# A change to a kernel

A Trainium2 kernel in raw Bass. Each change is traced through the code before it is run; then its result is given, and at the end why.

## The inputs

The reference program's inputs, by name, type and shape:

~~~text
L0_attn_x: float32 [8, 256, 128]
L0_attn_W_q: float32 [128, 128]
L0_attn_W_k: float32 [128, 128]
L0_attn_W_v: float32 [128, 128]
L0_attn_W_o: float32 [128, 128]
L0_ffn_gate_w: float32 [8, 128]
L0_ffn_shared_gate: float32 [256, 128]
L0_ffn_shared_up: float32 [256, 128]
L0_ffn_shared_down: float32 [128, 256]
L0_ffn_r_gate: float32 [8, 256, 128]
L0_ffn_r_up: float32 [8, 256, 128]
L0_ffn_r_down: float32 [8, 128, 256]
~~~

## The kernel

This version passes the check below. Parts that the changes do not touch are left out, as marked.

~~~python
from contextlib import ExitStack
import concourse.bass as bass
from concourse import mybir
from concourse.alu_op_type import AluOpType as ALU
import numpy as np
ACT = mybir.ActivationFunctionType
AX = mybir.AxisListType
F32 = mybir.dt.float32
BF16 = mybir.dt.bfloat16
I32 = mybir.dt.int32
U32 = mybir.dt.uint32
P = 128
D = 128
B, L = 8, 256
H, DH = 16, 8
F = 256
E = 8
N = B * L
TILES = N // P
CHUNK = 4
CHUNKS = TILES // CHUNK
SLOT_TILES = TILES + E - 1
FIRST = (4, 12)
STEP = [(slice(0, f), slice(f, TILES)) for f in FIRST]
BEFORE_RSTD = 3
HELD = 4
SURE = FIRST[1] - (E - 1)
LOADS = [(0, 2), (2, SURE), (SURE, 8), (8, 12), (12, 16), (16, 20), (20, SLOT_TILES)]
HOME = [f + E - 1 for f in FIRST]
PIECES = [(0, 2), (2, 4), (4, 8), (8, 12), (12, 14), (14, TILES)]
LOAD_OF = [k for k, (j0, j1) in enumerate(LOADS) for j in range(j0, j1)]
ROW = D + 1
EPS = 1e-5
KROWS = 64
MCOL = 6 * DH
QUADS = H // 4
def build(nc, x_in, wqkv_in, wo_in, wgate_in, shgu_in, shdn_in, rgu_in, rdn_in, tab_in, tabb_in, out):
    ctx = ExitStack()
    with ctx:
        def sb(name, shape, dt):
            return ctx.enter_context(nc.sbuf_tensor(name, shape, dt))
        def sem(name):
            return ctx.enter_context(nc.semaphore(name))
        def sems(name, n):
            return [sem(f"{name}{i}") for i in range(n)]
# ... lines 46 to 111 left out
        xs_dram = nc.dram_tensor("xs_sorted", (SLOT_TILES * P, ROW), F32, kind="Internal").ap()
        xs_slots = xs_dram.rearrange("(j p) d -> p j d", p=P)
        y_dram = nc.dram_tensor("y_by_token", (N + SLOT_TILES * P, D), F32, kind="Internal").ap()
# ... lines 115 to 134 left out
        bank = [ctx.enter_context(nc.psum_tensor(f"bank{i}", [P, 512], F32)) for i in range(8)]
# ... lines 136 to 140 left out
        def logits_of(n, b):
            s = STEP[n][b]
            return logits_bank[n][b][:, 0:(s.stop - s.start) * E]
        def turned_bank(n, c):
            return bank[2 * n + c % 2]
# ... lines 146 to 149 left out
        ln_stats, ln_rstd, xn_ready = sem("ln_stats"), sem("ln_rstd"), sem("xn_ready")
        xT_filled, xT_copied = sem("xT_filled"), sem("xT_copied")
        lg_filled = sem("lg_filled")
        top_ready, tanh_ready, score_ready, onehot_ready = (sem(n) for n in ("top_ready", "tanh_ready", "score_ready", "onehot_ready"))
# ... lines 154 to 174 left out
            def __init__(self, eng, s):
                self.eng, self.s, self.n = eng, s, 0
            def note(self, ins):
                ins.then_inc(self.s, 1)
                self.n += 1
            def link(self, ins):
                ins.then_inc(self.s, 1)
                self.n += 1
                self.eng.wait_ge(self.s, self.n)
        HH = H // 2
        AHEAD = 5
        def part_at(u, t, q, rows):
            return parts[u][:, t, :, q, :, rows]
        def by_half(a_):
            return a_.rearrange("p (f h d) -> p f h d", f=2, d=DH)
        class Turn:
            def __init__(self, i):
                self.i, self.u, self.v = i, i % 2, 1 - i % 2
                has = lambda k: 0 <= i + k < B
                self.e, self.m, self.pr, self.nx, self.nx2, self.f = (has(k) for k in (0, 1, 2, 3, 4, -1))
            def unit(self, n):
                k = n + H - HH + AHEAD
                b, half, k = (self.i + k // H, k % H // HH, k % HH)
                return (b, half, k) if 0 <= b < B else None
            def early(self, late):
                c = self.i - late - (B - CHUNKS)
                return c if 0 <= c < CHUNKS - 1 else None
        def work_of(name):
            return work[uses.index(name) % 2]
        def st_bank(i, h):
            return (H * i + h) % 3
        def attention(turn):
            for i in range(-2, B + 1):
                turn(Turn(i))
        def routed(turn):
            for j in range(-1, SLOT_TILES + 1):
                turn(j, j % 2, lambda d, j=j: 0 <= j + d < SLOT_TILES)
# ... lines 212 to 214 left out
            def turn_rows(b, half, t):
                u, s = b % 2, slice(t * P, (t + 1) * P)
                sp.wait_ge(part3, 2 * b + t + 1)
                if b >= 2:
                    sp.wait_ge(st_filled, H * (b - 2) + HH * (half + 1))
                sp.dma_start_transpose(
                    qkT[u][:, half, :, :, s].rearrange("p q r s -> p (q r) s"),
                    parts[u][:, t, half].rearrange("p q h c -> p (q h c)")).then_inc(qk_turned[half][u], 16)
            def attention_rows(batches):
                for b in batches:
                    for half in range(2):
                        for t in range(2):
                            turn_rows(b, half, t)
# ... lines 228 to 276 left out
            def ffn_rstd(n, c):
                pool.wait_ge(ln_stats, n * CHUNKS + c + 1)
                s = slice(c * CHUNK, (c + 1) * CHUNK)
                st.link(g.tensor_scalar_add(rstd[:, s], meanvar[:, s, 1], EPS))
                g.tensor_tensor(rstd[:, s], rstd[:, s], neghalf[:, s], ALU.pow).then_inc(ln_rstd, 1)
            def scatter(n, b, tiles):
                pool.wait_ge(slot_ready, 2 * n + b + 1)
                pool.wait_ge(slots_cleared, 16 * (n + 1))
                first = STEP[n][b].start
                done = sum(STEP[m][b].stop - STEP[m][b].start for m in range(n))
                for i in tiles:
                    pool.wait_ge(xs_ready[b], done + i - first + 1)
                    g.indirect_dma_start(
                        xs_dram, bass.IndirectOffsetOnAxis(ap=slot[:, i:i + 1], axis=0), xs[:, i, :], None,
                        bounds_check=SLOT_TILES * P - 1, oob_is_err=False).then_inc(scattered[b], 16)
            def scatter_results(n):
                for j in range(SLOT_TILES):
                    pool.wait_ge(xg_loaded[LOAD_OF[j]], 16 * (n + 1))
                    pool.wait_ge(ys_ready, n * SLOT_TILES + j + 1)
                    g.indirect_dma_start(
                        y_dram, bass.IndirectOffsetOnAxis(ap=xg[:, j, D:ROW].bitcast(U32), axis=0), ys[:, j, :], None,
                        bounds_check=N + SLOT_TILES * P - 1, oob_is_err=False).then_inc(y_scattered[int(j >= HOME[n])], 16)
                    if n == 0:
                        beside_routed(j)
# ... lines 301 to 316 left out
                def split_max(b, half):
                    w, h0 = b % 2, half * HH
                    pool.wait_ge(s_reduced, H * b + HH * half + HH)
                    m = negmax[:, w, :, h0:h0 + HH]
                    mc = [parts[w][:, :, half, 0, :, MCOL + k] for k in range(3)]
                    st.link(g.tensor_copy(mc[0], m))
                    st.link(g.tensor_tensor(mrem[:], m, mc[0], ALU.subtract))
                    st.link(g.tensor_copy(mc[1], mrem[:]))
                    g.tensor_tensor(mc[2], mrem[:], mc[1], ALU.subtract).then_inc(m_split, 1)
                def clear_max_parts():
                    pool.wait_ge(filled["mb"], i + 1)
                    for t in range(2):
                        g.memset(part_at(u, t, 0, slice(MCOL, MCOL + 3)), 0.0)
                def rotate(t):
                    pool.wait_ge(roped, 2 * (i + 2) + t + 1)
                    g.tensor_tensor(rot[:, t, :], rc[:, t, :], rs[:, t, :], ALU.add).then_inc(rotated, 1)
                def remainder(t):
                    pool.wait_ge(part1, 2 * (i + 2) + t + 1)
                    for q in range(2):
                        cols = slice(q * D, (q + 1) * D)
                        ins = g.tensor_tensor(by_half(rem[:, t, cols]), by_half(rot[:, t, cols]), part_at(u, t, q, slice(2 * DH, 3 * DH)), ALU.subtract)
                    ins.then_inc(rem_ready, 1)
                def third(t):
                    pool.wait_ge(part2, 2 * (i + 2) + t + 1)
                    for q, at in ((0, 3), (1, 0)):
                        ins = g.tensor_tensor(
                            part_at(u, t, q, slice(at * DH, (at + 1) * DH)), by_half(rem[:, t, q * D:(q + 1) * D]),
                            part_at(u, t, q, slice(5 * DH, 6 * DH)), ALU.subtract)
                    ins.then_inc(part3, 1)
                def values(t):
                    vs = vstage[:, v, t, :].rearrange("p (f s g d) -> p f s g d", f=2, s=2, g=4)
                    vd = vx[v][:, t].rearrange("p (f s g) c -> p f s g c", f=2, s=2)
                    for k in range(2):
                        ins = g.tensor_copy(vd[:, :, k, :, k * DH:(k + 1) * DH], vs[:, :, k])
                    if t == 1:
                        ins.then_inc(vx_ready, 1)
                def inverse_std():
                    pool.wait_ge(a_stats, i + 4)
                    st.link(g.tensor_scalar_add(rstd2[:, v, :], meanvar2[:, v, :, 1], EPS))
                    g.tensor_tensor(rstd2[:, v, :], rstd2[:, v, :], neghalf[:, 0:2], ALU.pow).then_inc(a_rstd, 1)
                def normalise_rows(t):
                    pool.wait_ge(a_rstd, i + 4)
                    g.tensor_scalar(xn2[:, v, t, :], x[:, 2 * (i + 3) + t, :], meanvar2[:, v, t, 0:1], rstd2[:, v, t:t + 1],
                                    ALU.subtract, ALU.mult).then_inc(a_xn, 1)
                def spread_values():
                    pool.wait_ge(emptied["qkv1"], i + 2)
                    if i >= 1:
                        pool.wait_ge(pv_done, 8 * i)
                    values(0)
                    values(1)
# ... lines 367 to 410 left out
            def beside_routed(j):
                if j == 13:
                    turn(Turn(-3), "deviation")
                if j == 15:
                    turn(Turn(-2), "deviation")
# ... lines 416 to 423 left out
        def _(act):
            a = nc.scalar
            def copy_chunk(n, c):
                act.wait_ge(xT_filled, n * CHUNKS + c + 1)
                a.copy(xnT[:, c * 512:(c + 1) * 512], turned_bank(n, c)[:]).then_inc(xT_copied, 1)
            def tanh(n, b):
                act.wait_ge(top_ready, 2 * n + b + 1)
                a.activation(tanh_half[:, STEP[n][b]], top[:, STEP[n][b]], ACT.Tanh, scale=0.5).then_inc(tanh_ready, 1)
            def scale(n, b, tiles):
                act.wait_ge(score_ready, 2 * n + b + 1)
                for i in tiles:
                    a.activation(xs[:, i, 0:D], xn[:, i, :], ACT.Copy, scale=score[:, i:i + 1]).then_inc(xs_ready[b], 1)
            def silu(n, c):
                act.wait_ge(sg_filled, n * CHUNKS + c + 1)
                if n * CHUNKS + c:
                    act.wait_ge(sh_ready, n * CHUNKS + c)
                for k in range(2):
                    ins = a.activation(sgate[:, k, :], gate_bank[k][:], ACT.Silu)
                    ins.then_inc(ssilu, 1)
# ... lines 443 to 449 left out
                    scale(n, 0, range(FIRST[0]))
                    tanh(n, 1)
                    silu(n, 0)
                    scale(n, 1, range(FIRST[0], 10))
                    silu(n, 1)
                    scale(n, 1, range(10, TILES))
                    silu(n, 2)
                else:
                    scale(n, 0, range(HELD, FIRST[1]))
                    silu(n, 1)
                    copy_chunk(n, CHUNKS - 1)
                    tanh(n, 1)
                    silu(n, 2)
                    scale(n, 1, range(FIRST[1], TILES))
                silu(n, 3)
                r = n * SLOT_TILES
                def copy_gT(j):
                    act.wait_ge(gT_filled, r + j + 1)
                    a.copy(xgT[:, j % 2, :], gT_bank[j % 2][:, 0:P]).then_inc(gT_copied, 1)
                def turn(j, u, has):
                    if has(1):
                        act.wait_ge(gu_filled, r + j + 2)
                        if r + j + 1 >= 2:
                            act.wait_ge(rh_ready, r + j)
                        a.activation(rsg[:, 1 - u, :], gu_bank[1 - u][:, 0:F], ACT.Silu).then_inc(rsilu, 1)
                    if has(3):
                        copy_gT(j + 3)
                    if has(0):
                        act.wait_ge(hT_filled, r + j + 1)
                        if r + j >= 2:
                            act.wait_ge(ry_filled, r + j - 1)
                        a.copy(rhT[:, u, :, :].rearrange("p k s -> p (k s)"), hT_bank[:, 0:2 * P]).then_inc(hT_copied, 1)
                    if n == 0 and j >= 21 and j < 23:
                        attention_turn(Turn(-2), j - 21)
                copy_gT(0)
                copy_gT(1)
                routed(turn)
            def attention_turn(T, piece=None):
                i, u, v = T.i, T.u, T.v
                def exponentials(h):
                    act.wait_ge(st_filled, 16 * i + h + 1)
                    if i >= 1 or h >= 8:
                        act.wait_ge(pv_done, 8 * i + h // 2 - 3)
                    a.activation(probs[:, h % 8, :], stbank[st_bank(i, h)][:], ACT.Exp, scale=float(DH) ** -0.5).then_inc(exp_done, 1)
                def copy_queries(name):
                    w, seq, half = (u, i, 1) if name == "mb" else (v, i + 1, 0)
                    act.wait_ge(filled[name], seq + 1)
                    a.copy(qkT[w][:, half, 0].rearrange("p r s -> p (r s)"), work_of(name)[:].bitcast(BF16)).then_inc(emptied[name], 1)
                def part(t, rows, src, into, ready, done):
                    act.wait_ge(ready, 2 * (i + 2) + t + 1)
                    if ready is rotated and i >= 0:
                        act.wait_ge(filled["mb"], i + 1)
                    for q in range(2):
                        part_of = by_half(src[:, t, q * D:(q + 1) * D])
                        dst = part_at(u, t, q, slice(0, MCOL)).rearrange("p f h (s d) -> p f h s d", s=6)[:, :, :, into[q], :]
                        ins = a.copy(dst, part_of.unsqueeze(3).to_broadcast([P, 2, HH, rows, DH]))
                    ins.then_inc(done, 1)
                def copy_turned():
                    act.wait_ge(filled["xT"], i + 4)
                    a.copy(xnT2[:, v, :], work_of("xT")[:, 0:L]).then_inc(emptied["xT"], 1)
                first = lambda t: part(t, 3, rot, (slice(0, 6, 2), slice(1, 4)), rotated, part1)
                second = lambda t: part(t, 2, rem, (slice(1, 6, 4), slice(4, 6)), rem_ready, part2)
                if piece is not None:
                    first(piece)
                    return
                if i == -2:
                    second(0)
                    second(1)
                    copy_turned()
                    return
                for n in range(H):
                    if T.e:
                        exponentials(n)
                    if i == -1 and n == 10:
                        a.activation(table_use[:, 1:2], neghalf[:, 0:1], ACT.Exp)
                    if n == 2 and T.f:
                        act.wait_ge(pv_done, 8 * i)
                        a.copy(pvs[:].rearrange("p f s -> p (f s)"), pvbank[:]).then_inc(pv_copied, 1)
                    if i == B and n == 4:
                        silu(1, 0)
                    if n == 4 and T.pr:
                        first(0)
                    if n == 6 and T.pr:
                        first(1)
                    if n == 7 and T.pr:
                        second(0)
                    if n == (8 if i == -1 else 9) and T.pr:
                        second(1)
                    if n == 8 and T.f:
                        act.wait_ge(filled["oT"], i)
                        a.copy(oT[:], work_of("oT")[:, 0:L]).then_inc(emptied["oT"], 1)
                    if n == 12 and T.m:
                        copy_queries("ma")
                    if n == 13 and T.nx and i >= 0:
                        copy_turned()
                    if i == B - 1 and n == 13:
                        tanh(1, 0)
                    if i == B and n == 0:
                        a.activation(table_use[:, 2:3], neghalf[:, 0:1], ACT.Silu)
                        scale(1, 0, range(HELD))
            act.wait_ge(consts_set, 2)
            a.activation(table_use[:, 0:1], neghalf[:, 0:1], ACT.Silu)
            for u in range(2):
                a.copy(parts[u][:].bitcast(F32).rearrange("p t f q h c -> p (t f q h c)"), zero[:].to_broadcast([P, 2048])).then_inc(buffers_cleared, 1)
            ffn(0)
            attention(attention_turn)
            ffn(1)
        @block.vector
        def _(dve):
            v_ = nc.vector
            st = Steps(dve, dve_step)
            def normalise(o_, x_, mv, r_):
                return v_.tensor_scalar(o_, x_, mv, r_, ALU.subtract, ALU.mult)
            def moments(n, c):
                if n == 0:
                    dve.wait_ge(x_loaded[c], 16)
                else:
                    dve.wait_ge(emptied["wo"], 2 * c + 2)
                for i in range(c * CHUNK, (c + 1) * CHUNK):
                    ins = v_.bn_stats(stats[:, i, :], x[:, i, :])
                st.link(ins)
                for i in range(c * CHUNK, (c + 1) * CHUNK):
                    ins = v_.bn_aggr(meanvar[:, i, :], stats[:, i, :])
                ins.then_inc(ln_stats, 1)
            def normalise_chunk(n, c):
                dve.wait_ge(ln_rstd, n * CHUNKS + c + 1)
                for i in range(c * CHUNK, (c + 1) * CHUNK):
                    ins = normalise(xn[:, i, :], x[:, i, :], meanvar[:, i, 0:1], rstd[:, i:i + 1])
                    ins.then_inc(xn_ready, 1)
            def copy_chunk(n, c):
                dve.wait_ge(xT_filled, n * CHUNKS + c + 1)
                v_.tensor_copy(xnT[:, c * 512:(c + 1) * 512], turned_bank(n, c)[:]).then_inc(xT_copied, 1)
            def choose(n, b):
                s = STEP[n][b]
                w = s.stop - s.start
                dve.wait_ge(lg_filled, 2 * n + b + 1)
                lg = logits_of(n, b).rearrange("p (i e) -> p i e", e=E)
                lg_all = lambda a_: a_[:, s].unsqueeze(2).to_broadcast([P, w, E])
                v_.tensor_reduce(top[:, s], lg, AX.X, ALU.max).then_inc(top_ready, 1)
                dve.wait_ge(top_ready, 2 * n + b + 1)
                st.link(v_.tensor_tensor(is_top[:, s, :], lg, lg_all(top), ALU.is_equal))
                em8 = eminus8.unsqueeze(1).to_broadcast([P, w, E])
                st.link(v_.tensor_tensor(is_top[:, s, :], is_top[:, s, :], em8, ALU.mult))
                st.link(v_.tensor_reduce(first_top[:, s], is_top[:, s, :], AX.X, ALU.min))
                st.link(v_.tensor_tensor(onehot[:, s, :], em8, lg_all(first_top), ALU.is_equal))
                v_.tensor_copy(onehotb[:, s, :], onehot[:, s, :]).then_inc(onehot_ready, 1)
            def weigh(n, b):
                s = STEP[n][b]
                dve.wait_ge(tanh_ready, 2 * n + b + 1)
                v_.tensor_scalar(score[:, s], tanh_half[:, s], 0.5, 0.5, ALU.mult, ALU.add).then_inc(score_ready, 1)
            def place(n, b):
                s = STEP[n][b]
                w = s.stop - s.start
                by_tile = lambda a_: a_.unsqueeze(1).to_broadcast([P, w, E])
                by_e = lambda a_, k: a_.unsqueeze(1).to_broadcast([P, E, k])
                flat = lambda a_: a_.rearrange("p s e -> p (s e)")
                dve.wait_ge(rank_filled, 2 * n + b + 1)
                ranks = rank.rearrange("p (i e) -> p i e", e=E)
                if b == 0:
                    count = ranks[:, FIRST[n], :].unsqueeze(1).unsqueeze(3).to_broadcast([P, 2, E, 16])
                    st.link(v_.tensor_tensor(over[:], count, limits.unsqueeze(2).to_broadcast([P, 2, E, 16]), ALU.is_ge))
                    st.link(v_.tensor_reduce(pages[:, 1:3, :], over[:], AX.X, ALU.add))
                    st.note(v_.tensor_tensor(moved[:, 0, :, E:2 * E], pages_to_start[:, :, E:2 * E], by_e(pages[:, 1, :], E), ALU.mult))
                    st.link(v_.tensor_tensor(moved[:, 1], pages_to_start, by_e(flat(pages[:, 1:3, :]), 2 * E), ALU.mult))
                    st.link(v_.tensor_reduce(starts[:, 1:3, :], moved[:], AX.X, ALU.add))
                    st.note(v_.scalar_tensor_tensor(out=limit[:, 1:3, :], in0=pages[:, 1:3, :], scalar=float(P), in1=starts[:, 1:3, :], op0=ALU.mult, op1=ALU.add))
                else:
                    count = ranks[:, TILES, :].unsqueeze(2).to_broadcast([P, E, 16])
                    st.link(v_.tensor_tensor(over[:, 0], count, limits[:, 1, :].unsqueeze(1).to_broadcast([P, E, 16]), ALU.is_ge))
                    st.link(v_.tensor_reduce(pages[:, 3, :], over[:, 0], AX.X, ALU.add))
                    st.link(v_.tensor_tensor(moved[:, 1], pages_to_start, by_e(flat(pages[:, 2:4, :]), 2 * E), ALU.mult))
                    st.link(v_.tensor_reduce(starts[:, 3, :], moved[:, 1], AX.X, ALU.add))
                    st.note(v_.scalar_tensor_tensor(out=limit[:, 3, :], in0=pages[:, 3, :], scalar=float(P), in1=starts[:, 3, :], op0=ALU.mult, op1=ALU.add))
                lo = 1 + b
                st.note(v_.tensor_tensor(further[:], starts[:, lo + 1, :], starts[:, lo, :], ALU.subtract))
                st.link(v_.tensor_tensor(slot8[:, s, :], ranks[:, s, :], by_tile(starts[:, lo, :]), ALU.add))
                st.link(v_.tensor_tensor(past[:, s, :], slot8[:, s, :], by_tile(limit[:, lo, :]), ALU.is_ge))
                st.link(v_.tensor_tensor(past[:, s, :], past[:, s, :], by_tile(further[:]), ALU.mult))
                st.link(v_.tensor_tensor(slot8[:, s, :], slot8[:, s, :], past[:, s, :], ALU.add))
                st.link(v_.tensor_tensor(slot8[:, s, :], slot8[:, s, :], onehot[:, s, :], ALU.mult))
                st.link(v_.tensor_reduce(slotf[:, s], slot8[:, s, :], AX.X, ALU.add))
                v_.tensor_copy(slot[:, s], slotf[:, s]).then_inc(slot_ready, 1)
            def find_experts(n):
                st.link(v_.tensor_tensor(ended[:], flat_limit.unsqueeze(1).to_broadcast([1, SLOT_TILES, 3 * E]),
                                         tile_row[0:1, :].unsqueeze(2).to_broadcast([1, SLOT_TILES, 3 * E]), ALU.is_le))
                st.link(v_.tensor_reduce(expertf[:], ended[:], AX.X, ALU.add))
                st.link(v_.tensor_copy(expert[:], expertf[:]))
                v_.tensor_scalar(expert[:], expert[:], E - 1, None, ALU.bitwise_and).then_inc(expert_ready, 1)
            flat_limit = limit[0:1, 1:4, :].rearrange("p s e -> p (s e)")
            def shared_hidden(n, c):
                k0 = n * CHUNKS + c
                dve.wait_ge(ssilu, 2 * k0 + 2)
                if k0 >= 2:
                    dve.wait_ge(sy_filled, k0 - 1)
                for k in range(2):
                    dve.wait_ge(su_filled, 2 * k0 + k + 1)
                    ins = v_.tensor_tensor(sh[:, c % 2, k, :], sgate[:, k, :], up_bank[k][:], ALU.mult)
                ins.then_inc(sh_ready, 1)
            def ffn(n):
                def shared_add(c):
                    dve.wait_ge(sy_filled, n * CHUNKS + c + 1)
                    s = slice(c * CHUNK, (c + 1) * CHUNK)
                    xc = x[:, s, :].rearrange("p i d -> p (i d)")
                    v_.scalar_tensor_tensor(out=xc, in0=down_bank[:], scalar=0.5, in1=xc, op0=ALU.mult, op1=ALU.add).then_inc(sy_added, 1)
# ... lines 654 to 685 left out
                def turn(j, u, has):
                    if has(1):
                        dve.wait_ge(rsilu, r + j + 2)
                        if r + j >= 1:
                            dve.wait_ge(hT_filled, r + j)
                        v_.tensor_tensor(rh[:, 1 - u, :], rsg[:, 1 - u, :], gu_bank[1 - u][:, F:2 * F], ALU.mult).then_inc(rh_ready, 1)
                    if has(-1):
                        dve.wait_ge(ry_filled, r + j)
                        v_.tensor_copy(ys[:, j - 1, :], ry_bank[:, 0:D]).then_inc(ys_ready, 1)
                    if n == 0:
                        beside_routed(j)
# ... lines 697 to 700 left out
            def add_experts(n, k):
                i0, i1 = PIECES[k]
                if i0 == 0:
                    dve.wait_ge(sy_added, CHUNKS * (n + 1))
                dve.wait_ge(y_loaded[k], 16 * (n + 1))
                v_.scalar_tensor_tensor(out=x[:, i0:i1, :], in0=yg[:, i0:i1, :], scalar=0.5, in1=x[:, i0:i1, :],
                                        op0=ALU.mult, op1=ALU.add).then_inc(ffn_added, i1 - i0)
            def turn(T, piece=None):
                i, u, v = T.i, T.u, T.v
                def copy_queries(name):
                    w, seq, half = (u, i, 1) if name == "mb" else (v, i + 1, 0)
                    dve.wait_ge(filled[name], seq + 1)
                    v_.tensor_copy(qkT[w][:, half, 0].rearrange("p r s -> p (r s)"), work_of(name)[:].bitcast(BF16)).then_inc(emptied[name], 1)
                def maxima(b, half, k):
                    w, h0 = b % 2, half * HH
                    dve.wait_ge(s_filled, H * b + HH * half + k + 1)
                    v_.tensor_reduce(negmax[:, w, :, h0 + k], sbank[(h0 + k) % 2][:].rearrange("p (t s) -> p t s", t=2),
                                     AX.X, ALU.max, negate=True).then_inc(s_reduced, 1)
# ... lines 719 to 734 left out
                        dve.wait_ge(vx_ready, i + 1)
                    v_.tensor_copy(vstage[:, u, t, :], bk[:, 2 * D:3 * D]).then_inc(emptied[name], 1)
                def tile(t, w=1):
                    return x[:, bass.ds(t, w), :].rearrange("p a d -> p (a d)")
                def moments_of(k, w):
                    dve.wait_ge(ffn_added, 2 * (i + k) + 2)
                    for t in range(2):
                        ins = v_.bn_stats(stats2[:, t, :], tile(2 * (i + k) + t))
                    st.link(ins)
                    for t in range(2):
                        ins = v_.bn_aggr(meanvar2[:, w, t, :], stats2[:, t, :])
                    ins.then_inc(a_stats, 1)
                def divide():
                    dve.wait_ge(filled["back"], i)
                    bk = work_of("back")[:]
                    st.link(v_.reciprocal(rden[:], bk.rearrange("p (x c) -> p x c", x=16)[:, :, 16:18]))
                    bk = bk.rearrange("p (x g c) -> p x g c", x=4, g=4)
                    ov = oatt[:].rearrange("p t (f s g d) -> p (t f) s g d", f=2, s=2, g=4)
                    rv = rden[:].rearrange("p (x g) s -> p x g s", x=4)
                    for k in range(2):
                        ins = v_.tensor_tensor(ov[:, :, k], bk[:, :, :, k * DH:(k + 1) * DH],
                                               rv[:, :, :, k].unsqueeze(3).to_broadcast([P, 4, 4, DH]), ALU.mult)
                    ins.then_inc(emptied["back"], 1)
                def normalise_batch():
                    dve.wait_ge(a_rstd, i + 4)
                    for t in range(2):
                        ins = normalise(xn2[:, v, t, :], tile(2 * (i + 3) + t), meanvar2[:, v, t, 0:1], rstd2[:, v, t:t + 1])
                        ins.then_inc(a_xn, 1)
                def add_attention():
                    dve.wait_ge(filled["wo"], i)
                    v_.tensor_tensor(tile(2 * (i - 1), 2), work_of("wo")[:, 0:L], tile(2 * (i - 1), 2), ALU.add).then_inc(emptied["wo"], 1)
                def copy_turned():
                    dve.wait_ge(filled["xT"], i + 4)
                    v_.tensor_copy(xnT2[:, v, :], work_of("xT")[:, 0:L]).then_inc(emptied["xT"], 1)
                if piece == "rows":
                    add_experts(0, i + 3)
                    moments_of(3, v)
                    return
                if piece == "normalise":
                    normalise_batch()
                    return
                if piece == "turned":
                    copy_turned()
                    return
                def rotate(t):
                    dve.wait_ge(roped, t + 1)
                    v_.tensor_tensor(rot[:, t, :], rc[:, t, :], rs[:, t, :], ALU.add).then_inc(rotated, 1)
                def remainder(t):
                    dve.wait_ge(part1, t + 1)
                    for q in range(2):
                        cols = slice(q * D, (q + 1) * D)
                        ins = v_.tensor_tensor(by_half(rem[:, t, cols]), by_half(rot[:, t, cols]), part_at(u, t, q, slice(2 * DH, 3 * DH)), ALU.subtract)
                    ins.then_inc(rem_ready, 1)
                def third(t):
                    dve.wait_ge(part2, t + 1)
                    for q, at in ((0, 3), (1, 0)):
                        ins = v_.tensor_tensor(
                            part_at(u, t, q, slice(at * DH, (at + 1) * DH)), by_half(rem[:, t, q * D:(q + 1) * D]),
                            part_at(u, t, q, slice(5 * DH, 6 * DH)), ALU.subtract)
                    ins.then_inc(part3, 1)
                if piece == "rope":
                    rope(0)
                    return
                if piece == "rotate":
                    rotate(0)
                    rope(1)
                    return
                if piece == "rotate on":
                    rotate(1)
                    return
                if piece == "remainder":
                    remainder(0)
                    return
                if i == -2:
                    remainder(1)
                    third(0)
                    third(1)
                    return
                if i == -1:
                    rope(0)
                    rope(1)
                for n in range(H):
                    if T.unit(n):
                        maxima(*T.unit(n))
                    if i == 0 and n == 9:
                        add_experts(0, 3)
                    if n == 13 and 0 <= i <= 1:
                        add_experts(0, i + 4)
                    if n == (4 if i == B - 1 else 10) and T.early(1) is not None:
                        normalise_chunk(1, T.early(1))
                    if i == B - 1 and n == 4:
                        copy_chunk(1, 0)
                        copy_chunk(1, 1)
                    if i == B - 1 and n == 6:
                        copy_chunk(1, 2)
                    if i == B - 1 and n == 11:
                        choose(1, 0)
                    if i == B - 1 and n == 14:
                        weigh(1, 0)
                        place(1, 0)
                    if n == 15 and T.early(0) is not None:
                        moments(1, T.early(0))
                    if i == -1 and n == 10:
                        add_experts(0, 2)
                        moments_of(3, v)
                    if n == 2 and T.pr and i >= 0:
                        rope(0)
                    if n == 4 and T.pr and i >= 0:
                        rope(1)
                    if n == (4 if i == B else 7) and T.f:
                        divide()
                    if i == B and n == 5:
                        shared_hidden(1, 0)
                    if n == 5 and T.e:
                        copy_queries("mb")
                    if n == 12 and T.f:
                        add_attention()
                    if n == 15 and i == -1:
                        copy_turned()
                    if n == 15 and T.nx2:
                        moments_of(4, u)
            def beside_routed(j):
                if j == 15:
                    turn(Turn(-3), "rows")
                if j == 16:
                    turn(Turn(-2), "rows")
                if j == 17:
                    turn(Turn(-3), "normalise")
                if j == 18:
                    turn(Turn(-3), "turned")
                if j == 19:
                    turn(Turn(-2), "rope")
                if j == 20:
                    turn(Turn(-2), "rotate")
                if j == 21:
                    turn(Turn(-2), "rotate on")
                    turn(Turn(-2), "normalise")
                if j == 22:
                    turn(Turn(-2), "remainder")
            st.note(v_.memset(moved[:, 0, :, 0:E], 0.0))
            st.link(v_.memset(xg[:], 0.0))
            moments(0, 0)
            dve.wait_ge(tab_loaded, 32)
            v_.tensor_copy(xg[:, :, D].bitcast(I32), spare_no).then_inc(slots_set, 1)
            v_.tensor_copy(spare[:], spare_no)
            v_.tensor_copy(xs[:, :, D].bitcast(I32), token_no)
            ffn(0)
            attention(turn)
            ffn(1)
        @block.tensor
        def _(pe):
            t_ = nc.tensor
            def mm(o_, l, r, start=True, stop=True, **k):
                return t_.matmul(o_, l, r, start=start, stop=stop, **k)
            def turn_chunk(n, c):
                pe.wait_ge(xn_ready, (n * CHUNKS + c + 1) * CHUNK)
                if c >= 2:
                    pe.wait_ge(xT_copied, n * CHUNKS + c - 1)
                for i in range(CHUNK):
                    ins = t_.transpose(turned_bank(n, c)[:, i * P:(i + 1) * P], xn[:, c * CHUNK + i, :], ident)
                ins.then_inc(xT_filled, 1)
            def logits(n, c):
                if n == 0 and c == 0:
                    pe.wait_ge(gate_loaded, 16)
                pe.wait_ge(xT_copied, n * CHUNKS + c + 1)
                b = int(c * CHUNK >= FIRST[n])
                for i in range(c * CHUNK, (c + 1) * CHUNK):
                    at = (i - STEP[n][b].start) * E
                    ins = mm(logits_of(n, b)[:, at:at + E], xnT[:, i * P:(i + 1) * P], wgate[:])
                if (c + 1) * CHUNK == STEP[n][b].stop:
                    ins.then_inc(lg_filled, 1)
            def count(n, b):
                pe.wait_ge(onehot_ready, 2 * n + b + 1)
                if b:
                    pe.wait_ge(slot_ready, 2 * n + 1)
                oh = onehotb[:]
                s = STEP[n][b]
                mm(rank[:, s.start * E:s.stop * E], upper, oh[:, s, :].rearrange("p i e -> p (i e)"), start=(b == 0), stop=False, skip_group_check=True)
                for i in range(s.start, s.stop):
                    w = TILES - i
                    ins = mm(rank[:, (i + 1) * E:].rearrange("p (i e) -> p i e", e=E), onesb,
                             oh[:, i:i + 1, :].to_broadcast([P, w, E]), start=False, stop=(i == s.stop - 1), skip_group_check=True)
                ins.then_inc(rank_filled, 1)
            def shared_gate(n, c, halves=range(2)):
                k0 = n * CHUNKS + c
                if k0:
                    pe.wait_ge(ssilu, 2 * k0)
                for k in halves:
                    ins = mm(gate_bank[k][:], shgu[:, k * P:(k + 1) * P], xnT[:, c * 512:(c + 1) * 512])
                if k:
                    ins.then_inc(sg_filled, 1)
            def shared_up(n, c):
                k0 = n * CHUNKS + c
                if k0:
                    pe.wait_ge(sh_ready, k0)
                for k in range(2):
                    mm(up_bank[k][:], shgu[:, F + k * P:F + (k + 1) * P], xnT[:, c * 512:(c + 1) * 512]).then_inc(su_filled, 1)
            def shared_down(n, c):
                k0 = n * CHUNKS + c
                pe.wait_ge(sh_ready, k0 + 1)
                if k0:
                    pe.wait_ge(sy_added, k0)
                for i in range(CHUNK):
                    for k in range(2):
                        ins = mm(down_bank[:, i * P:(i + 1) * P], sh[:, c % 2, k, i * P:(i + 1) * P], shdn[:, k, :],
                                 start=(k == 0), stop=(k == 1))
                ins.then_inc(sy_filled, 1)
            def ffn(n):
                if n == 0:
                    pe.wait_ge(tab_loaded, 32)
                    turn_chunk(n, 0)
                    logits(n, 0)
                    turn_chunk(n, 1)
                    logits(n, 1)
                    count(n, 0)
                    turn_chunk(n, 2)
                    turn_chunk(n, 3)
                    logits(n, 2)
                    logits(n, 3)
                    pe.wait_ge(shw_loaded, 32)
                    shared_gate(n, 0, [0])
                    count(n, 1)
                    shared_gate(n, 0, [1])
                    shared_up(n, 0)
                    shared_gate(n, 1)
                    shared_up(n, 1)
                    shared_down(n, 0)
                    shared_gate(n, 2)
                else:
                    shared_gate(n, 1)
                    shared_up(n, 1)
                    pe.wait_ge(emptied["wo"], B)
                    shared_down(n, 0)
                    turn_chunk(n, CHUNKS - 1)
                    logits(n, CHUNKS - 1)
                    shared_down(n, 1)
                    count(n, 1)
                    shared_gate(n, 2)
                shared_up(n, 2)
                if n == 0:
                    shared_down(n, 1)
                shared_gate(n, 3)
                shared_up(n, 3)
                shared_down(n, 2)
                pe.wait_ge(expert_ready, n + 1)
                pe.load(expert_regs, expert[0:1, :])
                experts = [t_.snap(r_, min_val=0, max_val=E - 1) for r_ in expert_regs]
                shared_down(n, 3)
                r = n * SLOT_TILES
                if n == 0:
                    pe.wait_ge(rw_loaded, 32)
                def turn_g(j):
                    if j < 2 or LOAD_OF[j] != LOAD_OF[j - 1]:
                        pe.wait_ge(xg_loaded[LOAD_OF[j]], 16 * (n + 1))
                    if r + j >= 2:
                        pe.wait_ge(gT_copied, r + j - 1)
                    t_.transpose(gT_bank[j % 2][:, 0:P], xg[:, j, 0:D], ident).then_inc(gT_filled, 1)
                def turn(j, u, has):
                    if has(1):
                        pe.wait_ge(gT_copied, r + j + 2)
# ... lines 995 to 1023 left out
            def attention_turn(T, piece=None):
                i, u, v = T.i, T.u, T.v
                def work_bank(name):
                    at = uses.index(name)
                    for back in range(2, 3 * len(uses), 2):
                        before_ = uses[(at - back) % len(uses)]
                        seq = i - (back - at + len(uses) - 1) // len(uses) + lag[before_]
                        if 0 <= seq < B:
                            pe.wait_ge(emptied[before_], seq + 1)
                            break
                    return work_of(name)
                def turn_parts(name):
                    w, half = (u, 1) if name == "mb" else (v, 0)
                    to = work_bank(name)[:].bitcast(BF16)
                    for pair in range(4):
                        for t in range(2):
                            at = (2 * pair + t) * P
                            ins = t_.transpose(to[:, at:at + P], parts[w][:, t, half, 0, 2 * pair:2 * pair + 2, :].rearrange("p a c -> p (a c)"), identb)
                    ins.then_inc(filled[name], 1)
                def scores(b, half, k):
                    at = H * b + HH * half + k
                    if k == 0:
                        pe.wait_ge(qk_turned[half][b % 2], 32 * (b // 2 + 1))
                    if at >= 2:
                        pe.wait_ge(s_reduced, at - 1)
                def score_part(b, half, k, t):
                    rows, at = slice(k % 2 * KROWS, (k % 2 + 1) * KROWS), H * b + HH * half + k
                    ins = mm(sbank[at % 2][:, t * L:(t + 1) * L], qkT[b % 2][rows, half, 0, k // 2, t * P:(t + 1) * P], qkT[b % 2][rows, half, 1, k // 2, :])
                    if t:
                        ins.then_inc(s_filled, 1)
                def scores_t(h):
                    if h % HH == 0:
                        pe.wait_ge(emptied[("ma", "mb")[h // HH]], i + 1)
                    if H * i + h >= 3:
                        pe.wait_ge(exp_done, H * i + h - 2)
                def score_t_part(h, k):
                    rows, half, r = slice(h % 2 * KROWS, (h % 2 + 1) * KROWS), h // HH, h % HH // 2
                    ins = mm(stbank[st_bank(i, h)][:, k * L:(k + 1) * L], qkT[u][rows, half, 1, r, k * P:(k + 1) * P], qkT[u][rows, half, 0, r, :])
                    if k:
                        ins.then_inc(st_filled, 1)
                def values(b, m):
                    if m == 0:
                        pe.wait_ge(vx_ready, b + 1)
                        if b >= 1:
                            pe.wait_ge(pv_copied, b)
                    pe.wait_ge(exp_done, H * b + 2 * m + 2)
                    f_, s2 = m // 4, m // 2 % 2
                    for c in range(2):
                        for h in (2 * m, 2 * m + 1):
                            g = h % 4
                            ins = mm(pvbank[32 * g:32 * g + 32, f_ * L:(f_ + 1) * L], vx[b % 2][:, c, h, :],
                                     probs[:, h % 8, c * L:(c + 1) * L], start=(s2 == 0 and c == 0), stop=(s2 == 1 and c == 1))
                    ins.then_inc(pv_done, 1)
                def project(t):
                    w = work_bank(f"qkv{t}")
                    if t == 0:
                        pe.wait_ge(emptied["xT"], i + 3)
                    mm(w[:, 0:3 * D], xnT2[:, u, t * P:(t + 1) * P], wqkv[:]).then_inc(filled[f"qkv{t}"], 1)
                def turn_back():
                    w = work_bank("back")
                    pe.wait_ge(pv_copied, i)
                    for c in range(4):
                        ins = t_.transpose(w[:, c * P:(c + 1) * P], pvs[:, c % 2, (c // 2) * P:(c // 2 + 1) * P], ident)
                    ins.then_inc(filled["back"], 1)
                def turn_out():
                    w = work_bank("oT")
                    pe.wait_ge(emptied["back"], i)
                    for t in range(2):
                        ins = t_.transpose(w[:, t * P:(t + 1) * P], oatt[:, t, :], ident)
                    ins.then_inc(filled["oT"], 1)
                def project_out():
                    w = work_bank("wo")
                    pe.wait_ge(emptied["oT"], i)
                    for t in range(2):
                        ins = mm(w[:, t * P:(t + 1) * P], oT[:, t * P:(t + 1) * P], wo[:])
                    ins.then_inc(filled["wo"], 1)
                def turn_normalised():
                    w = work_bank("xT")
                    pe.wait_ge(a_xn, 2 * (i + 3) + 2)
                    for t in range(2):
                        ins = t_.transpose(w[:, t * P:(t + 1) * P], xn2[:, v, t, :], ident)
                    ins.then_inc(filled["xT"], 1)
                if piece == "rows":
                    turn_normalised()
                    return
                if piece == "project":
                    project(0)
                    project(1)
                    return
                if i == -2:
                    turn_normalised()
                    return
                if i == -1:
                    project(0)
                    project(1)
                for n in range(H):
                    unit = T.unit(n)
                    if unit:
                        scores(*unit)
                        score_part(*unit, 0)
                    if T.e:
                        scores_t(n)
                        score_t_part(n, 0)
                    if unit:
                        score_part(*unit, 1)
                    if T.e:
                        score_t_part(n, 1)
                    if i == B - 1 and n == 4:
                        for c in range(2):
                            pe.wait_ge(s_reduced, H * B)
                            turn_chunk(1, c)
                    if i == B - 1 and n == 7:
                        turn_chunk(1, 2)
                    if i == B - 1 and n in (8, 10, 11):
                        logits(1, (8, 10, 11).index(n))
                    if i == B - 1 and n == 14:
                        count(1, 0)
                    if i == B and n == 4:
                        pe.wait_ge(exp_done, H * B)
                        shared_gate(1, 0)
                    if i == B and n == 6:
                        pe.wait_ge(pv_copied, B)
                        shared_up(1, 0)
                    if n in (0, 2) and T.f:
                        values(i - 1, 6 + n // 2)
                    if n in (1, 3) and T.pr and i >= 0:
                        project(n // 2)
                    if n == 5 and T.e:
                        pe.wait_ge(m_split, 2 * i + 2)
                        turn_parts("mb")
                    if n == 6 and T.e:
                        values(i, 0)
                    if n in (6, 8, 10, 12, 14) and T.e:
                        values(i, n // 2 - 2)
                    if n == (4 if i == B else 7) and T.f:
                        turn_back()
                    if n == 9 and T.f:
                        turn_out()
                    if n == 11 and T.f:
                        project_out()
                    if n == 13 and T.m:
                        pe.wait_ge(m_split, 2 * (i + 1) + 1)
                        turn_parts("ma")
                    if n == (15 if i == -1 else 14) and T.nx:
                        turn_normalised()
            expert_regs = [pe.alloc_register(f"expert{k}") for k in range(SLOT_TILES)]
            ffn(0)
            for s_ in (gT_copied, rh_ready, hT_copied, ys_ready):
                pe.wait_ge(s_, SLOT_TILES)
            attention(attention_turn)
            ffn(1)
TAB_COLS = P + 4 * DH + 4 * E + 2 * E * E + E + SLOT_TILES + TILES + SLOT_TILES
TABB_COLS = 3 * P
def tables():
    f = np.float32
    freqs = np.exp((-np.log(10000.0)).astype(f) * np.arange(0, DH, 2, dtype=f) / f(DH)).astype(f)
    angle = (np.arange(L, dtype=f)[:, None] * freqs).astype(f)
    by_tile = lambda a: a.reshape(2, P, DH).transpose(1, 0, 2).reshape(P, 2 * DH)
    cos = by_tile(np.repeat(np.cos(angle), 2, axis=1))
    sin = by_tile(np.stack([-np.sin(angle), np.sin(angle)], axis=-1))
    row = lambda a: np.tile(np.asarray(a, f).reshape(1, -1), (P, 1))
    ones = np.ones((E, E))
    tab = np.concatenate([np.eye(P, dtype=f), cos, sin, row([np.arange(1, 17) * P, np.arange(16) * P + 1]),
                          row(P * np.concatenate([np.triu(ones, 1), np.tril(ones, -1)], axis=1)), row(np.arange(E) - E),
                          row(np.arange(SLOT_TILES) * P), np.arange(N, dtype=f).reshape(P, TILES), N + np.arange(SLOT_TILES * P, dtype=f).reshape(-1, P).T], axis=1)
    tabb = np.concatenate([np.eye(P), np.triu(np.ones((P, P)), 1), np.ones((P, P))], axis=1)
    return np.ascontiguousarray(tab, f), tabb
def kernel(L0_attn_x, L0_attn_W_q, L0_attn_W_k, L0_attn_W_v, L0_attn_W_o, L0_ffn_gate_w, L0_ffn_shared_gate,
           L0_ffn_shared_up, L0_ffn_shared_down, L0_ffn_r_gate, L0_ffn_r_up, L0_ffn_r_down):
    import ml_dtypes
    import concourse.bacc as bacc
    from concourse.bass_utils import run_bass_kernel_spmd as run
    tab, tabb = tables()
    cols = lambda *a: np.concatenate([np.transpose(w) for w in a], axis=1)
    two = np.concatenate([np.transpose(L0_ffn_r_gate, (2, 0, 1)), np.transpose(L0_ffn_r_up, (2, 0, 1))], axis=2)
    arrays = {
        "x": np.reshape(np.transpose(np.reshape(L0_attn_x, (TILES, P, D)), (1, 0, 2)), (P, TILES * D)),
        "wqkv": cols(L0_attn_W_q, L0_attn_W_k, L0_attn_W_v),
        "wo": np.transpose(L0_attn_W_o),
        "wgate": np.transpose(L0_ffn_gate_w),
        "shgu": cols(L0_ffn_shared_gate, L0_ffn_shared_up),
        "shdn": np.transpose(np.reshape(np.transpose(L0_ffn_shared_down), (2, P, D)), (1, 0, 2)),
        "rgu": np.reshape(two, (D, E * 2 * F)),
        "rdn": np.reshape(np.transpose(np.reshape(L0_ffn_r_down, (E, D, 2, P)), (3, 0, 2, 1)), (P, E * 2 * D)),
        "tab": tab,
        "tabb": tabb.astype(ml_dtypes.bfloat16),
    }
    arrays = {k: np.ascontiguousarray(v) for k, v in arrays.items()}
    nc = bacc.Bacc("TRN2", target_bir_lowering=False, num_devices=1)
    aps = [nc.dram_tensor("in_" + k, v.shape, mybir.dt.from_np(v.dtype), kind="ExternalInput").ap() for k, v in arrays.items()]
    out = nc.dram_tensor("out_x", (P, TILES * D), F32, kind="ExternalOutput").ap()
    build(nc, *aps, out)
    r = run(nc, [{"in_" + k: v for k, v in arrays.items()}], core_ids=[0])
    return np.reshape(np.transpose(np.reshape(r.results[0]["out_x"], (P, TILES, D)), (1, 0, 2)), (B, L, D))
~~~

## The check

Each version is built for the chip and then run in the instruction-level simulator with its race detector on. The run must end, and the outputs must be finite and agree with the reference within bounds. A version can fail by a data race, a semaphore race, a deadlock, NaN or inf, wrong values, a read of memory that it has not written, or a refusal by the build. The simulator fills memory that was never written with NaN and refuses most reads of bytes that still belong to an earlier tile.

## Change 1, to the kernel above

~~~diff
--- before.py
+++ after.py
@@ -542,7 +542,7 @@
                         copy_queries("ma")
                     if n == 13 and T.nx and i >= 0:
                         copy_turned()
-                    if i == B - 1 and n == 13:
+                    if i == B - 1 and n == 11:
                         tanh(1, 0)
                     if i == B and n == 0:
                         a.activation(table_use[:, 2:3], neghalf[:, 0:1], ACT.Silu)
@@ -827,9 +827,9 @@
                         copy_chunk(1, 1)
                     if i == B - 1 and n == 6:
                         copy_chunk(1, 2)
-                    if i == B - 1 and n == 11:
+                    if i == B - 1 and n == 9:
                         choose(1, 0)
-                    if i == B - 1 and n == 14:
+                    if i == B - 1 and n == 13:
                         weigh(1, 0)
                         place(1, 0)
                     if n == 15 and T.early(0) is not None:
@@ -896,7 +896,7 @@
             def logits(n, c):
                 if n == 0 and c == 0:
                     pe.wait_ge(gate_loaded, 16)
-                pe.wait_ge(xT_copied, n * CHUNKS + c + 1)
+                pe.wait_ge(xT_copied, n * CHUNKS + c + 1 + (n == 1 and c == 0))
                 b = int(c * CHUNK >= FIRST[n])
                 for i in range(c * CHUNK, (c + 1) * CHUNK):
                     at = (i - STEP[n][b].start) * E
@@ -1132,11 +1132,11 @@
                         for c in range(2):
                             pe.wait_ge(s_reduced, H * B)
                             turn_chunk(1, c)
-                    if i == B - 1 and n == 7:
+                    if i == B - 1 and n == 6:
                         turn_chunk(1, 2)
-                    if i == B - 1 and n in (8, 10, 11):
-                        logits(1, (8, 10, 11).index(n))
-                    if i == B - 1 and n == 14:
+                    if i == B - 1 and n in (7, 8, 9):
+                        logits(1, n - 7)
+                    if i == B - 1 and n == 13:
                         count(1, 0)
                     if i == B and n == 4:
                         pe.wait_ge(exp_done, H * B)
~~~

### Trace

1. The diff, in order.
 - ACT: `tanh(1, 0)` moves from n=13 to n=11 of turn i=7; touches top, tanh_half, top_ready, tanh_ready.
 - DVE: `choose(1, 0)` moves n=11 to 9; `weigh` and `place` move 14 to 13. Touches the logits bank, onehot, rank, score, slot.
 - PE `logits`: the xT_copied target rises by 1 for n=1, c=0.
 - PE: `turn_chunk(1, 2)` moves 7 to 6 (bank 2); `logits(1, 0..2)` move from 8, 10, 11 to 7, 8, 9; `count(1, 0)` moves 14 to 13.

2. Semaphore values. For n=1, `n * CHUNKS + c + 1` gives 5, 6, 7; the added term makes it 6, 6, 7. On DVE `copy_chunk(1, 0)` and `(1, 1)` at n=4 raise xT_copied to 5 and 6, and `copy_chunk(1, 2)` at n=6 raises it to 7. One engine makes these increments, in order; ACT's copy of chunk 3 comes only in `ffn(1)`. For n=0 the term is False, so those targets stay the same.

3. Can PE n=6 block for ever? `turn_chunk(1, 2)` waits xn_ready 28 and xT_copied 5. Both come from DVE n=4: `T.early(1)` at i=7 is 7-1-4=2, so chunk 2 is normalised first, then chunks 0 and 1 are copied. DVE n=4 waits ln_rstd 7 and xT_filled 5 and 6; the latter come from PE n=4. The Pool line order is partly left out. Of the printed Pool waits, those on filled["mb"], pv_done and s_reduced reach at most 8 (PE n=5), 56 (PE n=2) and 128 for such a turn. None needs `values(7, 0)`, which now follows the moved transpose within PE n=6. No cycle is visible.

4. Does the earlier transpose overwrite bank 2 too soon? `turned_bank(1, 2)` is bank[2], last holding chunk 0. Target 4+2-1=5 means that copy has completed. Closed.

5. Why does logits(1, 0) need 6 now? The lines defining logits_bank are left out. If that bank is bank 3, chunk 1's DVE read must finish before PE writes there: the Trainium skill's PSUM page says a bank shared by two engines at once is a collision even at different columns. Formerly, `scores_t(8)` at PE n=8 waited emptied["mb"] 8, made by DVE n=5 after both copies, so order was inherited. At n=7 that wait is still ahead, and target 6 replaces it exactly.

6. What if the logits were in bank 2? PE at the old n=8 would then have written it with nothing ordering the n=6 copy of chunk 2 before, so the old code would have had the conflict. The stbank, work and pv banks stay in attention use through these steps. Bank 3 is the consistent reading, though not a printed line.

7. Logits to choose. c=2 ends at tile 12 = STEP[1][0].stop, so lg_filled goes 2 to 3 at PE n=9; `choose(1, 0)` waits for 3. DVE first passes n=7 `divide`, needing filled["back"] 7 from PE n=7, where `turn_back` follows `logits(1, 0)`, whose copies were at DVE n=4. PE n=8 needs emptied["mb"], DVE n=5. PE n=9 needs 7, DVE n=6. All sources precede their waits. `turn_out` then finds emptied["back"] made before choose.

8. ACT n=11. `tanh` waits top_ready 3, the first result of choose at DVE n=9, which needs PE n=9. PE there needs exp_done 112+9-2=119, so exponential 6. ACT n=8's oT copy waits filled["oT"] 7, from `turn_out` at PE n=9, and PE n=9 needs nothing beyond exponential 6. Exponentials 8 to 11 need pv_done 57 to 58, from PE n=6. No cycle.

9. Count and place. PE n=13 waits onehot_ready 3, from choose; `scores_t(13)` needs exp_done 123, exponential 10, ahead of the tanh. DVE n=13 waits tanh_ready 3 and rank_filled 3; both exist or follow from earlier positions. DVE n=12 needs filled["wo"] 7, PE n=11, not blocked by the move.

10. Does count(1, 0) hit a live bank? rank must survive until `count(1, 1)`, past `turn_chunk(1, 3)` filling bank 3, so bank 2 fits; its definition is left out. onehot_ready comes after the chunk 2 copy and the logits reads on DVE, covering either turned bank. The attention scores in these banks ended at s_reduced 128, awaited at PE n=4.

11. Overwritten SBUF: tanh_half, score, onehotb and slot were last used by the first ffn; the top_ready, tanh_ready and rank_filled waits are still in force, and choose still precedes count. weigh still precedes its reader `scale(1, 0, range(HELD))` through score_ready.

12. Weighing. The riskiest new access is `logits(1, 0)` at n=7 beside the chunk 1 copy; the raised xT_copied target of 6 closes it. Unseen bank definitions and Pool order leave some doubt. The forecast is that the version passes.

Verdict before the run: it passes the check (chance of passing: 88 in 100).

### Result

The version passed the check. It also gave the right result on a Trainium2 chip.

## Why change 1 passed

A near version failed with a data race:

~~~text
PsumBankConflict: PSUM bank conflict (core 0): PE WRITE(bank3) and the earlier DVE READ(bank3) both use PSUM bank 3, partitions 0-31, and nothing orders them: the earlier instruction is DVE instruction #471 and engine PE is only synchronized with DVE instructions through #470.
Prior Instruction I-2839 : DVE TensorCopy wait:S[xT_filled]>=6 out=[dt.float32@xnT_set+512:[[2048, 128], [1, 512]]] in=[dt.float32@bank3_set:[[512, 128], [1, 512]]]  update:S[xT_copied]++1
[cut]
~~~

From that version to this one:

~~~diff
--- before.py
+++ after.py
@@ -897,5 +897,5 @@
                 if n == 0 and c == 0:
                     pe.wait_ge(gate_loaded, 16)
-                pe.wait_ge(xT_copied, n * CHUNKS + c + 1)
+                pe.wait_ge(xT_copied, n * CHUNKS + c + 1 + (n == 1 and c == 0))
                 b = int(c * CHUNK >= FIRST[n])
                 for i in range(c * CHUNK, (c + 1) * CHUNK):
~~~

The place that could most easily have broken is PSUM bank 3. `turned_bank(1, 1)` is `bank[3]`; DVE's `copy_chunk(1, 1)` reads it, while the first logits matmul, moved to PE n=7, writes a bank whose definition is left out.

The line that keeps it right is `pe.wait_ge(xT_copied, n * CHUNKS + c + 1 + (n == 1 and c == 0))`: for n=1, c=0 it waits for 6. DVE issues both copies at n=4, chunk 0 raising the count to 5 and chunk 1 to 6, so PE starts after the bank 3 read has completed.

The near version waits for 5 only. Its message names a PE write to bank3 and the DVE TensorCopy that waits `xT_filled>=6` and writes `xnT_set+512`, which is chunk 1's copy, with PE synchronized only through the DVE instruction before it. That fits the single line that differs; the PE write is likely `logits(1, 0)`, since the message does not name it.

The rule comes from the message and agrees with the PSUM skill page: two engines on one bank and quadrant must be ordered, even at different columns. In the kernel before the change `logits(1, 0)` stood at PE n=8, after `scores_t(8)`, whose wait on `emptied["mb"]` is met by DVE's `copy_queries("mb")` at n=5, behind both copies.

The trace in hindsight. Step 5 decided it: target 6 replaces the order that `scores_t(8)` used to give. Step 9 is false where it says "rank_filled 3; both exist or follow from earlier positions": `count(1, 0)` stands at PE n=13, the same position as `place`. It is still no cycle, since it needs onehot_ready 3 from DVE n=9. Steps 5, 6 and 10 rested on left-out bank definitions, step 3 on left-out Pool order; the message supports bank 3 for the logits, and the pass settles the deadlock doubt. Bank 2 for rank stays unprinted.

To carry over. When a PSUM write is moved earlier on its engine, list the waits it moves ahead of, and check that some remaining wait still covers every other engine's read of that bank, including reads of other data in it.
